# Startup of a fused attention and MoE layer kernel: tensor-engine warm-up, later row turning, row copies moved to the scalar engine, and rearranged startup waits

A Trainium2 kernel in raw Bass, reviewed for correctness before it was run.

## The reference

~~~python
import numpy as np
import jax
import jax.numpy as jnp
def _softmax(x, axis=-1):
    return jax.nn.softmax(x, axis=axis)
def _gelu(x):
    return jax.nn.gelu(x, approximate=True)
def _silu(x):
    return jax.nn.silu(x)
def _sigmoid(x):
    return jax.nn.sigmoid(x)
def _layernorm(x, axis=-1, eps=1e-05):
    m = jnp.mean(x, axis=axis, keepdims=True)
    v = jnp.var(x, axis=axis, keepdims=True)
    return (x - m) / jnp.sqrt(v + eps)
def _scatter_add(tgt, idx, src, axis=0):
    return tgt.at[idx].add(src)
def _segment_sum(src, seg, n):
    return jax.ops.segment_sum(src, seg, n)
kernel_name = 'mk_prb_d1_jaxref_r8_8176f8'
def setup_inputs(seed: int=0):
    np.random.seed(seed)
    _w = jnp.asarray
    def _L0_attn_setup():
        import jax, jax.numpy as jnp
        import numpy as np
        B, S, D, H, DH = (4, 256, 128, 16, 64)
        SCALE = 1.0 / DH ** 0.5
        LN_EPS = 1e-05
        def _layer_norm(x, gamma, beta):
            mu = jnp.mean(x, axis=-1, keepdims=True)
            var = jnp.mean(jnp.square(x - mu), axis=-1, keepdims=True)
            return gamma * (x - mu) * jax.lax.rsqrt(var + LN_EPS) + beta
        key = jax.random.key(seed)
        ks = jax.random.split(key, 5)
        h = jax.random.normal(ks[0], (B, S, D), dtype=jnp.float32)
        Wq = SCALE * jax.random.normal(ks[1], (D, H * DH), dtype=jnp.float32)
        Wk = SCALE * jax.random.normal(ks[2], (D, H * DH), dtype=jnp.float32)
        Wv = SCALE * jax.random.normal(ks[3], (D, H * DH), dtype=jnp.float32)
        Wo = SCALE * jax.random.normal(ks[4], (H * DH, D), dtype=jnp.float32)
        gamma = jnp.ones((D,), dtype=jnp.float32)
        beta = jnp.zeros((D,), dtype=jnp.float32)
        return {'h': h, 'Wq': Wq, 'Wk': Wk, 'Wv': Wv, 'Wo': Wo, 'gamma': gamma, 'beta': beta}
    _L0_attn_in = _L0_attn_setup()
    def _L0_ffn_setup():
        import jax, jax.numpy as jnp
        import numpy as np
        D_MODEL, D_FF, N_EXPERTS, TOP_K = (128, 256, 8, 2)
        B, S = (2, 256)
        key = jax.random.key(seed)
        ks = jax.random.split(key, 6)
        sd = 1.0 / np.sqrt(D_MODEL)
        sf = 1.0 / np.sqrt(D_FF)
        return {'x': jax.random.normal(ks[0], (B, S, D_MODEL), jnp.float32), 'router_w': jax.random.normal(ks[1], (N_EXPERTS, D_MODEL), jnp.float32) * sd, 'gate_w': jax.random.normal(ks[2], (N_EXPERTS, D_MODEL, D_FF), jnp.float32) * sd, 'gate_b': jnp.zeros((N_EXPERTS, D_FF), jnp.float32), 'up_w': jax.random.normal(ks[3], (N_EXPERTS, D_MODEL, D_FF), jnp.float32) * sd, 'up_b': jnp.zeros((N_EXPERTS, D_FF), jnp.float32), 'down_w': jax.random.normal(ks[4], (N_EXPERTS, D_FF, D_MODEL), jnp.float32) * sf, 'down_b': jnp.zeros((N_EXPERTS, D_MODEL), jnp.float32)}
    _L0_ffn_in = _L0_ffn_setup()
    _d = {'L0_attn_h': _L0_attn_in['h'], 'L0_attn_Wq': _L0_attn_in['Wq'], 'L0_attn_Wk': _L0_attn_in['Wk'], 'L0_attn_Wv': _L0_attn_in['Wv'], 'L0_attn_Wo': _L0_attn_in['Wo'], 'L0_attn_gamma': _L0_attn_in['gamma'], 'L0_attn_beta': _L0_attn_in['beta'], 'L0_ffn_router_w': _L0_ffn_in['router_w'], 'L0_ffn_gate_w': _L0_ffn_in['gate_w'], 'L0_ffn_gate_b': _L0_ffn_in['gate_b'], 'L0_ffn_up_w': _L0_ffn_in['up_w'], 'L0_ffn_up_b': _L0_ffn_in['up_b'], 'L0_ffn_down_w': _L0_ffn_in['down_w'], 'L0_ffn_down_b': _L0_ffn_in['down_b']}
    _x0 = _d['L0_attn_h']
    _d['L0_attn_h'] = jax.random.normal(jax.random.fold_in(jax.random.key(seed), 1), (4, 512, 128), dtype=_x0.dtype)
    del _x0
    return _d
def reference(L0_attn_h, L0_attn_Wq, L0_attn_Wk, L0_attn_Wv, L0_attn_Wo, L0_attn_gamma, L0_attn_beta, L0_ffn_router_w, L0_ffn_gate_w, L0_ffn_gate_b, L0_ffn_up_w, L0_ffn_up_b, L0_ffn_down_w, L0_ffn_down_b):
    def _L0_attn_ref(h, Wq, Wk, Wv, Wo, gamma, beta):
        import jax, jax.numpy as jnp
        import numpy as np
        B, S, D, H, DH = (4, 256, 128, 16, 64)
        SCALE = 1.0 / DH ** 0.5
        LN_EPS = 1e-05
        def _layer_norm(x, gamma, beta):
            mu = jnp.mean(x, axis=-1, keepdims=True)
            var = jnp.mean(jnp.square(x - mu), axis=-1, keepdims=True)
            return gamma * (x - mu) * jax.lax.rsqrt(var + LN_EPS) + beta
        b, s, d = h.shape
        q = (h @ Wq).reshape(b, s, H, DH)
        k = (h @ Wk).reshape(b, s, H, DH)
        v = (h @ Wv).reshape(b, s, H, DH)
        scores = jnp.einsum('bind,bjnd->bijn', q, k) * SCALE
        probs = jax.nn.softmax(scores, axis=2)
        attn_vec = jnp.einsum('bijn,bjnd->bind', probs, v).reshape(b, s, H * DH)
        attn_out = attn_vec @ Wo
        return _layer_norm(h + attn_out, gamma, beta)
    def _L0_ffn_ref(x, router_w, gate_w, gate_b, up_w, up_b, down_w, down_b):
        import jax, jax.numpy as jnp
        import numpy as np
        D_MODEL, D_FF, N_EXPERTS, TOP_K = (128, 256, 8, 2)
        B, S = (2, 256)
        b, s, d = x.shape
        xf = x.reshape(b * s, d)
        n = xf.shape[0]
        router_logits = xf @ router_w.T
        probs = jax.nn.softmax(router_logits, axis=-1)
        topv, topi = jax.lax.top_k(probs, TOP_K)
        mask = jnp.zeros_like(probs).at[jnp.arange(n)[:, None], topi].set(1.0)
        probs = probs * mask
        probs = probs / (probs.sum(axis=-1, keepdims=True) + 1e-09)
        g = jnp.einsum('nd,edf->nef', xf, gate_w) + gate_b
        u = jnp.einsum('nd,edf->nef', xf, up_w) + up_b
        h = jax.nn.silu(g) * u
        expert_out = jnp.einsum('nef,efd->ned', h, down_w) + down_b
        y = jnp.einsum('ne,ned->nd', probs, expert_out)
        return y.reshape(b, s, d)
    x = L0_attn_h
    xn = _layernorm(x, axis=-1)
    x = x + _L0_attn_ref(xn, L0_attn_Wq, L0_attn_Wk, L0_attn_Wv, L0_attn_Wo, L0_attn_gamma, L0_attn_beta) + _L0_ffn_ref(xn, L0_ffn_router_w, L0_ffn_gate_w, L0_ffn_gate_b, L0_ffn_up_w, L0_ffn_up_b, L0_ffn_down_w, L0_ffn_down_b)
    return x
_drawn_inputs = setup_inputs
def setup_inputs(seed=0):
    import zlib
    import numpy as np
    out = dict(_drawn_inputs(seed))
    spreads = {'L0_attn_gamma': (1.0, 0.2),
     'L0_attn_beta': (0.0, 0.1),
     'L0_ffn_gate_b': (0.0, 0.339),
     'L0_ffn_up_b': (0.0, 0.336),
     'L0_ffn_down_b': (0.0, 0.1)}
    factors = {}
    for name, (base, spread) in spreads.items():
        noise = np.random.default_rng([zlib.crc32(name.encode()), seed]).standard_normal(out[name].shape)
        drawn = base * np.exp(spread * noise) if base else spread * noise
        out[name] = jnp.asarray(drawn.astype(out[name].dtype))
    for name, factor in factors.items():
        out[name] = (out[name] * factor).astype(out[name].dtype)
    return out
~~~

## The kernel before

This version passed the check below.

Parts that the change does not touch are left out, as marked.

~~~python
from contextlib import ExitStack
import concourse.bass as bass
from concourse import mybir
ALU = mybir.AluOpType
ACT = mybir.ActivationFunctionType
AX = mybir.AxisListType
F32 = mybir.dt.float32
F32R = mybir.dt.float32r
P = 128
B, S, D = 4, 512, 128
T = B * S
NT = T // P
TB = S // P
DH = 64
NP = 8
E = 8
F = 256
NF = F // P
EPS = 1e-5
SCALE = DH ** -0.5
def layer_kernel(nc: bass.Bass, x, wq, wk, wv, wo, gamma, beta, router_w,
                 gate_w, gate_b, up_w, up_b, down_w, down_b, out):
    xr = x.rearrange("b (t p) d -> p (b t) d", p=P)
    outr = out.rearrange("b (t p) d -> p (b t) d", p=P)
    with ExitStack() as ctx:
        def sb(name, shape, dt=F32):
            return ctx.enter_context(nc.sbuf_tensor(name, shape, dt))
        def sem(name):
            return ctx.enter_context(nc.semaphore(name))
        ident = sb("ident", [P, P])
        ones = sb("ones", [P, P])
        ones_r = sb("ones_r", [P, P], F32R)
        pick = sb("pick", [P, TB])
        rest = sb("rest", [P, NT, D])
        xn = sb("xn", [P, NT, D])
        xt_hi = sb("xt_hi", [P, T], F32R)
        xt_lo = sb("xt_lo", [P, T], F32R)
        gb = sb("gb", [P, 2, D])
        prob = sb("prob", [P, NT, E])
        above = sb("above", [P, NT, E, E])[:, :, :, :]
        rank = sb("rank", [P, NT, E])[:, :, :]
        biast = sb("biast", [P, 2, E * NF])
        bias_now = sb("bias_now", [P, 2, 2, NF])
        down_bias = sb("down_bias", [E, D])
        small = sb("small", [P, 8, NT])
        stats = sb("stats", [P, NT, 6])
        mv = sb("mv", [P, NT, 2])
        stats2 = sb("stats2", [P, NT, 6])
        mv2 = sb("mv2", [P, NT, 2])
        rows = sb("rows", [P, 2, D])
        grow = sb("grow", [1, 2, D])
        rw_hi = sb("rw_hi", [P, E], F32R)
        rw_lo = sb("rw_lo", [P, E], F32R)
        wqk_hi = sb("wqk_hi", [P, 2, NP * P], F32R)
# ... lines 55 to 74 left out
        w_lo = [sb(f"w_lo{i}", [P, 2, F], F32R)[:, :, :] for i in range(2)]
        wd = [sb(f"wd{i}", [P, NF, D])[:, :, :] for i in range(2)]
        hid = [sb(f"hid{i}", [P, NF, S])[:, :, :] for i in range(2)]
        gated = [sb(f"gated{c}", [P, S])[:, :] for c in range(NF)]
        probt = sb("probt", [E, S])[:, :]
        raw = probs[:, 1, :, :, :].rearrange("p k h s -> p (k h s)")
        wqk = raw[:, 0:2 * NP * P].rearrange("p (a n) -> p a n", a=2)
        wv_in = raw[:, 2 * NP * P:3 * NP * P]
        bias_rows, router_rows = rows[0:2 * E * NF, 0, :], rows[0:E, 1, :]
        psum = ctx.enter_context(nc.psum_tensor("psum", [P, 8, 512], F32))
        sc_bank, mx_bank = 0, 4
# ... lines 86 to 90 left out
        turn_bank = 5
        rows_bank = 3
        gate_bank, down_bank, probt_bank = 0, 4, 6
        x_loaded = [sem(f"x_loaded{b}") for b in range(B)]
# ... lines 95 to 97 left out
        wo_loaded = sem("wo_loaded")
        const_made = sem("const_made")
        pick_made = sem("pick_made")
        wv_rounded = sem("wv_rounded")
        wv_split = sem("wv_split")
        wqk_rounded = sem("wqk_rounded")
        w_split = sem("w_split")
        w_split_all = sem("w_split_all")
        stat_step = sem("stat_step")
        var_ready = sem("var_ready")
        var_log = sem("var_log")
        root_ready = sem("root_ready")
        xn_ready = sem("xn_ready")
        xt_turned = sem("xt_turned")
        xt_hi_ready = sem("xt_hi_ready")
        xt_lo_ready = sem("xt_lo_ready")
        rows_turned = sem("rows_turned")
        rows_kept = sem("rows_kept")
        logits_ready = sem("logits_ready")
        logits_kept = sem("logits_kept")
# ... lines 118 to 162 left out
        UNITS = NP * B
        LAST = UNITS - 1
        def slice_of(u):
# ... lines 166 to 168 left out
            if j < TB:
                return (TB * b + j, 1) if b else None
            return (TB * (b + 1) + j - TB, 0) if b + 1 < B else None
        def slices_before(u):
            return 2 * TB + sum(slice_of(i) is not None for i in range(u))
        def v_needed(u):
            b, pair = u // NP, u % NP
            return NP * b + (2 * TB if pair >= TB or b == 0 else TB)
        def share_bank(u):
            return 7 if u < LAST - 1 else 6
        block = ctx.enter_context(nc.Block())
        @block.tensor
        def _(pe):
            def turn(b, bank):
                for k in range(TB):
                    pe.wait_ge(xn_ready, TB * b + k + 1)
                    mm = pe.transpose(psum[:, bank, P * k:P * k + P], xn[:, TB * b + k, :], ident[:, :])
                mm.then_inc(xt_turned, 1)
            def turn_rows():
                pe.wait_ge(rows_loaded, 96)
                n = 2 * E * NF
                pe.transpose(psum[:, rows_bank, 0:n], bias_rows, ident[0:n, 0:n])
                pe.transpose(psum[:, rows_bank, 64:64 + E], router_rows, ident[0:E, 0:E])
                for a in range(2):
                    mm = pe.matmul(psum[:, rows_bank, 128 + D * a:128 + D * a + D], ones[0:1, :], grow[:, a, :],
                                   start=True, stop=True)
                mm.then_inc(rows_turned, 1)
            def project_v(t, half, bank):
                cols, tok = slice(512 * half, 512 * half + 512), slice(P * t, P * t + P)
                o = psum[:, bank, :]
                pe.matmul(o, xt_hi[:, tok], wv_hi[:, cols], start=True, stop=False)
                pe.matmul(o, xt_hi[:, tok], wv_lo[:, cols], start=False, stop=False)
                pe.matmul(o, xt_lo[:, tok], wv_hi[:, cols], start=False, stop=True).then_inc(v_ready, 1)
            def route_logits(b, bank):
                pe.wait_ge(xt_lo_ready, b + 1)
                for t in range(TB * b, TB * b + TB):
                    at = E * (t % TB)
                    o, tok = psum[:, bank, at:at + E], slice(P * t, P * t + P)
                    pe.matmul(o, xt_hi[:, tok], rw_hi[:, :], start=True, stop=False)
                    pe.matmul(o, xt_hi[:, tok], rw_lo[:, :], start=False, stop=False)
                    mm = pe.matmul(o, xt_lo[:, tok], rw_hi[:, :], start=False, stop=True)
                mm.then_inc(logits_ready, 1)
            def project(u):
                b, pair = u // NP, u % NP
                tok, cols = slice(S * b, S * b + S), slice(P * pair, P * pair + P)
                if pair == 0:
                    pe.wait_ge(xt_lo_ready, b + 1)
                if u == 0:
                    pe.wait_ge(w_split, 2)
                if u == 2:
                    pe.wait_ge(w_split_all, 1)
                for which, bank in ((1, k_bank), (0, q_bank)):
                    o = psum[:, bank, :]
                    if u >= 3:
                        pe.wait_ge(*((o_copied, u - 2) if which else (inv_ready, 2 * u - 5)))
                    elif u >= 1:
                        pe.wait_ge(lo_ready, 2 * u - which)
                    pe.matmul(o, wqk_hi[:, which, cols], xt_hi[:, tok], start=True, stop=False)
                    pe.matmul(o, wqk_lo[:, which, cols], xt_hi[:, tok], start=False, stop=False)
                    pe.matmul(o, wqk_hi[:, which, cols], xt_lo[:, tok], start=False, stop=True).then_inc(qk_ready, 1)
            def scores_for_max(u, qt):
                par = u % 2
                if qt == 0:
                    pe.wait_ge(hi_ready, 2 * u + 2)
                else:
                    pe.wait_ge(top_ready, 4 * u + qt)
                for h in range(2):
                    of = slice(DH * h, DH * h + DH)
                    mm = pe.matmul(psum[:, mx_bank + h, :], q_hi[of, par, P * qt:P * qt + P], k_hi[of, par, :],
                                   start=True, stop=True)
                mm.then_inc(top_scores, 1)
            def turn_max(u):
                pe.wait_ge(top_ready, 4 * u + 4)
                pe.transpose(turned, q_top[:, u % 2, :], ident[:, :]).then_inc(top_turned, 1)
            def scores(u, kt):
                par, keys = u % 2, slice(P * kt, P * kt + P)
                for n, (of_k, of_q) in enumerate(((k_hi, q_hi), (k_lo, q_hi), (k_hi, q_lo))):
                    for h in range(2):
                        of = slice(DH * h, DH * h + DH)
                        pe.matmul(psum[:, sc_bank + 2 * (kt % 2) + h, :], of_k[of, par, keys], of_q[of, par, :],
                                  start=(n == 0), stop=False)
            def scores_shift(u, kt):
                for h in range(2):
                    of = slice(DH * h, DH * h + DH)
                    mm = pe.matmul(psum[:, sc_bank + 2 * (kt % 2) + h, :], ones_r[of, :], shift[of, u % 2, :],
                                   start=False, stop=True)
                mm.then_inc(scores_ready, 1)
            def values(u, kt):
# ... lines 257 to 263 left out
            def denominators(u):
# ... lines 265 to 267 left out
                for h in range(2):
                    mm = pe.matmul(den_psum[DH * h:DH * h + DH, :], ones[:, 0:DH], psums[:, u % 2, h, :],
                                   start=True, stop=True)
                mm.then_inc(den_ready, 1)
            def last_denominators():
# ... lines 273 to 280 left out
            def output_share(u):
                pe.wait_ge(o_ready, u + 1)
                bank = share_bank(u)
                for t in range(TB):
                    mm = pe.matmul(psum[:, bank, P * t:P * t + P], o_norm[:, P * t:P * t + P],
                                   wo_sb[:, u % NP, :], start=True, stop=True)
                mm.then_inc(wo_ready, 1)
            def unit(u):
                more = u + 1 < UNITS
                pe.wait_ge(lo_ready, 2 * u + 2)
                pe.wait_ge(*((probs_ready, 4 * u - 1) if u else (v_kept, 2 * TB)))
                scores(u, 0)
                if u:
# ... lines 294 to 298 left out
                if 3 <= u <= 5:
                    pe.wait_ge(xt_lo_ready, u - 1)
                if u == 0 or 6 <= u <= 8:
                    pe.wait_ge(logits_kept, u - 4 if u else 1)
                if more:
                    scores_for_max(u + 1, 0)
# ... lines 305 to 344 left out
            def routed_bias(b):
# ... lines 346 to 348 left out
                for k in range(TB):
                    mm = pe.matmul(psum[:, probt_bank + 1, P * k:P * k + P], probt[:, P * k:P * k + P],
                                   down_bias[:, :], start=True, stop=True)
                mm.then_inc(bias_ready, 1)
            def gate_up(e, par, blk, c, first):
                step = 8 * e + 2 * blk + c
                if not (first and blk == 0):
                    pe.wait_ge(hid_ready, step - 1)
                tok, f = slice(S * blk, S * blk + S), slice(P * c, P * c + P)
                for which in range(2):
                    o = psum[:, gate_bank + 2 * c + which, :]
                    pe.matmul(o, w_hi[par][:, which, f], xt_hi[:, tok], start=True, stop=False)
                    pe.matmul(o, w_lo[par][:, which, f], xt_hi[:, tok], start=False, stop=False)
                    mm = pe.matmul(o, w_hi[par][:, which, f], xt_lo[:, tok], start=False, stop=True)
                mm.then_inc(gate_ready, 1)
            def down(e, par, blk, first):
                n = 4 * e + blk
                pe.wait_ge(hid_ready, 2 * n + 2)
                if not (first and blk < 2):
                    pe.wait_ge(y_added, 4 * n - 4)
                for t in range(TB):
                    for c in range(NF):
                        mm = pe.matmul(psum[:, down_bank + blk % 2, P * t:P * t + P],
                                       hid[blk % 2][:, c, P * t:P * t + P], wd[par][:, c, :],
                                       start=(c == 0), stop=(c == NF - 1))
                mm.then_inc(down_ready, 1)
            def expert(e, par, first):
                pe.wait_ge(w_parted, 2 * e + 2)
                for blk in range(B):
                    for c in range(NF):
                        gate_up(e, par, blk, c, first)
                    if blk:
                        down(e, par, blk - 1, first)
                    elif not first:
                        down(e - 1, 1 - par, B - 1, False)
            pe.wait_ge(const_made, 3)
            turn_rows()
            turn(0, turn_bank)
            project(0)
            for t in range(TB):
                scores_for_max(0, t)
                if t == 0:
                    pe.wait_ge(wv_split, 2)
                for half in range(2):
                    n = 2 * t + half
                    if n == rows_bank:
                        pe.wait_ge(rows_kept, 4)
                    if n >= 4:
                        pe.wait_ge(v_kept, n - 3)
                    project_v(t, half, n % 4)
            turn_max(0)
            project(1)
            route_logits(0, turn_bank)
            for u in range(UNITS):
                unit(u)
            pe.wait_ge(o_copied, LAST)
            pe.wait_ge(probs_ready, 4 * LAST + 4)
            for kt in range(TB):
                values(LAST, kt)
            last_denominators()
            pe.wait_ge(o_copied, LAST + 1)
            output_share(LAST - 1)
            pe.wait_ge(w_parted, 2)
            gate_up(0, 0, 0, 0, True)
            gate_up(0, 0, 0, 1, True)
            gate_up(0, 0, 1, 0, True)
            gate_up(0, 0, 1, 1, True)
            pe.wait_ge(share_copied, LAST)
            output_share(LAST)
            down(0, 0, 0, True)
            for blk in range(2, B):
                for c in range(NF):
                    gate_up(0, 0, blk, c, True)
                down(0, 0, blk - 1, True)
            pe.wait_ge(w_parted, 4)
            pe.wait_ge(prob_ready, 1)
            pe.wait_ge(share_copied, LAST + 1)
            pe.wait_ge(inv_ready, 2 * LAST + 2)
            for blk in range(B):
                for c in range(NF):
                    gate_up(1, 1, blk, c, False)
                turn_prob(blk)
                down(*((1, 1, blk - 1) if blk else (0, 0, B - 1)), False)
                routed_bias(blk)
            with pe.Fori(1, E // 2) as twice:
                for par in range(2):
                    expert(2 * twice + par, par, False)
            down(E - 1, 1, B - 1, False)
        @block.scalar
        def _(act):
            def inverse_root(g, n):
                act.wait_ge(var_ready, n)
                act.activation(small[:, 1, g], small[:, 0, g], ACT.Ln).then_inc(var_log, 1)
                act.wait_ge(var_log, 1 if n == 1 else 2)
                act.activation(small[:, 2, g], small[:, 1, g], ACT.Exp, scale=-0.5).then_inc(root_ready, 1)
            def round_wv(half):
                cols = slice(512 * half, 512 * half + 512)
                act.activation(wv_hi[:, cols], wv_in[:, cols], ACT.Copy).then_inc(wv_rounded, 1)
            def copy_xt(b, bank):
                act.wait_ge(xt_turned, b + 1)
                act.activation(xt_hi[:, S * b:S * b + S], psum[:, bank, :], ACT.Copy).then_inc(xt_hi_ready, 1)
            def keep_v(n, t, half, bank):
                act.wait_ge(v_ready, n + 1)
                act.activation(v_now[:, t % TB, 512 * half:512 * half + 512], psum[:, bank, :], ACT.Copy)\
                   .then_inc(v_kept, 1)
            def keep_logits(b, bank):
                act.wait_ge(logits_ready, b + 1)
                act.activation(prob[:, TB * b:TB * b + TB, :].rearrange("p t e -> p (t e)"),
                               psum[:, bank, 0:TB * E], ACT.Copy).then_inc(logits_kept, 1)
            def upper(u):
                par = u % 2
                act.wait_ge(qk_ready, 2 * u + 1)
                act.activation(k_hi[:, par, :], psum[:, k_bank, :], ACT.Copy).then_inc(hi_ready, 1)
                act.wait_ge(qk_ready, 2 * u + 2)
                act.activation(q_hi[:, par, :], psum[:, q_bank, :], ACT.Copy).then_inc(hi_ready, 1)
            def copy_output(u):
                act.wait_ge(pv_done, u + 1)
                act.activation(o_raw[:, u % 2, :], o_psum, ACT.Copy).then_inc(o_copied, 1)
            def guess_inverse(u):
                act.wait_ge(den_ready, u + 1)
                act.activation(guess[:, :], den_psum, ACT.Ln).then_inc(log_ready, 1)
                act.wait_ge(log_ready, u + 1)
                act.activation(guess[:, :], guess[:, :], ACT.Exp, scale=-1.0).then_inc(guess_ready, 1)
            def copy_share(u):
                act.wait_ge(wo_ready, u + 1)
                if u >= 1:
                    act.wait_ge(added, u)
                act.activation(share[:, :], psum[:, share_bank(u), :], ACT.Copy).then_inc(share_copied, 1)
            def exponent(u, kt):
                act.wait_ge(scores_ready, 4 * u + kt + 1)
# ... lines 479 to 500 left out
                if u + 2 < UNITS:
                    upper(u + 2)
                if 2 <= u <= 4:
                    copy_xt(u - 1, turn_bank)
                if 5 <= u <= 7:
                    keep_logits(u - 4, turn_bank)
                if u == 1:
                    inverse_root(slice(TB, NT), 4)
            def gate(e, par, blk, c):
                step = 8 * e + 2 * blk + c
                act.wait_ge(gate_ready, step + 1)
                if not (isinstance(e, int) and e == 0 and blk == 0):
                    act.wait_ge(hid_ready, step - 1)
                act.activation(gated[c], psum[:, gate_bank + 2 * c, :], ACT.Silu,
                               bias=bias_now[:, par, 0, c:c + 1]).then_inc(silu_ready, 1)
            def expert(e, par):
                act.wait_ge(bias_set, e + 1)
                for blk in range(B):
                    for c in range(NF):
                        gate(e, par, blk, c)
            act.dma_start(wv_in, wv).then_inc(wv_loaded, 16)
            act.preload_act_table_set("natural_log_exp_and_others")
            inverse_root(slice(0, TB), 1)
            act.wait_ge(wv_loaded, 16)
            round_wv(0)
            round_wv(1)
            copy_xt(0, turn_bank)
            upper(0)
            act.wait_ge(wqk_loaded, 32)
            act.activation(wqk_hi[:, :, 2 * P:], wqk[:, :, 2 * P:], ACT.Copy).then_inc(wqk_rounded, 1)
            for n in range(2 * TB):
                keep_v(n, n // 2, n % 2, n % 4)
            upper(1)
            keep_logits(0, turn_bank)
            for u in range(UNITS):
                unit(u)
            copy_output(LAST)
            guess_inverse(LAST)
            copy_share(LAST - 1)
            act.wait_ge(bias_set, 1)
            for blk in range(B):
                for c in range(NF):
                    gate(0, 0, blk, c)
                if blk == 1:
                    copy_share(LAST)
            act.wait_ge(bias_set, 2)
            for blk in range(B):
                for c in range(NF):
                    gate(1, 1, blk, c)
                act.wait_ge(probt_turned, blk + 1)
                if blk:
                    act.wait_ge(bias_ready, blk)
                act.activation(probt, psum[0:E, probt_bank, :], ACT.Copy).then_inc(probt_kept, 1)
                if blk == 2:
                    act.wait_ge(base_var, 1)
                    act.activation(small[:, 1, :], small[:, 0, :], ACT.Sqrt).then_inc(base_root, 1)
            with act.Fori(1, E // 2) as twice:
# ... lines 558 to 560 left out
        def _(dve):
# ... lines 562 to 568 left out
                dve.wait_ge(stat_step, step)
                for t in range(TB * b, TB * b + TB):
                    dve.bn_aggr(mv[:, t, :], stats[:, t, :]).then_inc(stat_step, 1)
                step += TB
                dve.wait_ge(stat_step, step)
                g = slice(TB * b, TB * b + TB)
                dve.tensor_scalar(small[:, 0, g], mv[:, g, 1], EPS, None, ALU.add).then_inc(var_ready, 1)
            def roots(g, n):
                nonlocal step
                dve.wait_ge(root_ready, n)
                for out, a, b in ((3, 2, 2), (3, 3, 0), (3, None, None), (2, 2, 3)):
                    if a is None:
                        dve.tensor_scalar(small[:, 3, g], small[:, 3, g], -0.5, 1.5, ALU.mult, ALU.add)\
                           .then_inc(stat_step, 1)
                    else:
                        dve.tensor_tensor(small[:, out, g], small[:, a, g], small[:, b, g], ALU.mult)\
                           .then_inc(stat_step, 1)
                    step += 1
                    dve.wait_ge(stat_step, step)
            def norm(b):
                for t in range(TB * b, TB * b + TB):
                    dve.scalar_tensor_tensor(out=xn[:, t, :], in0=rest[:, t, :], scalar=mv[:, t, 0:1],
                                             in1=small[:, 2, t:t + 1].to_broadcast([P, D]),
                                             op0=ALU.subtract, op1=ALU.mult).then_inc(xn_ready, 1)
            def lower_xt(b, bank):
                dve.wait_ge(xt_hi_ready, b + 1)
                dve.tensor_tensor(xt_lo[:, S * b:S * b + S], psum[:, bank, :],
                                  xt_hi[:, S * b:S * b + S].bitcast(F32), ALU.subtract).then_inc(xt_lo_ready, 1)
            def keep_rows():
                dve.wait_ge(rows_turned, 1)
                dve.tensor_copy(biast[:, :, :].rearrange("p a n -> p (a n)"), psum[:, rows_bank, 0:2 * E * NF])\
                   .then_inc(rows_kept, 1)
                dve.tensor_copy(rw_hi[:, :], psum[:, rows_bank, 64:64 + E]).then_inc(rows_kept, 1)
                dve.tensor_copy(gb[:, :, :].rearrange("p a n -> p (a n)"), psum[:, rows_bank, 128:128 + 2 * D])\
                   .then_inc(rows_kept, 1)
                dve.wait_ge(rows_kept, 3)
                dve.tensor_tensor(rw_lo[:, :], psum[:, rows_bank, 64:64 + E], rw_hi[:, :].bitcast(F32), ALU.subtract)\
                   .then_inc(rows_kept, 1)
            def route_shift():
                dve.wait_ge(logits_kept, B)
                dve.tensor_reduce(small[:, 4, :], prob[:, :, :], AX.X, ALU.max).then_inc(route_step, 1)
                dve.wait_ge(route_step, 1)
                top = small[:, 4, :].unsqueeze(2).to_broadcast([P, NT, E])
                dve.tensor_tensor(prob[:, :, :], prob[:, :, :], top, ALU.subtract).then_inc(shifted, 1)
            inv = small[:, 6, :].unsqueeze(2).to_broadcast([P, NT, E])
            def route_softmax():
                dve.wait_ge(exp_ready, 1)
                dve.tensor_reduce(small[:, 5, :], prob[:, :, :], AX.X, ALU.add).then_inc(route_step, 1)
                dve.wait_ge(route_step, 2)
                dve.reciprocal(small[:, 6, :], small[:, 5, :]).then_inc(route_step, 1)
                dve.wait_ge(route_step, 3)
                dve.tensor_tensor(prob[:, :, :], prob[:, :, :], inv, ALU.mult).then_inc(route_step, 1)
            def route_compare():
                dve.wait_ge(route_step, 4)
                for k in range(E):
                    for lo, hi, op in ((0, k + 1, ALU.is_gt), (k + 1, E, ALU.is_ge)):
                        if hi > lo:
                            other = prob[:, :, k:k + 1].to_broadcast([P, NT, hi - lo])
                            dve.tensor_tensor(above[:, :, lo:hi, k], other, prob[:, :, lo:hi], op)\
                               .then_inc(route_step, 1)
            compared = 4 + 2 * E - 1
            def route_rank():
                dve.wait_ge(route_step, compared)
# ... lines 632 to 661 left out
            def set_shift(u):
                dve.wait_ge(top_turned, u + 1)
                dve.tensor_tensor(shift[:, u % 2, :].rearrange("p (t q) -> p t q", t=TB),
                                  turned.unsqueeze(1).to_broadcast([P, TB, P]),
                                  pick[:, :].unsqueeze(2).to_broadcast([P, TB, P]), ALU.mult).then_inc(shift_ready, 1)
            def invert(u):
                dve.wait_ge(guess_ready, u + 1)
# ... lines 669 to 710 left out
            def set_bias(e, par):
                if not isinstance(e, int) or e:
                    dve.wait_ge(silu_ready, 8 * e)
                dve.tensor_scalar(bias_now[:, par, :, :], biast[:, :, bass.ds(NF * e, NF)], 0.0, None, ALU.add)\
                   .then_inc(bias_set, 1)
                dve.wait_ge(bias_set, e + 1)
            def multiply(e, par, blk, c):
                step = 8 * e + 2 * blk + c
                dve.wait_ge(silu_ready, step + 1)
                if not (isinstance(e, int) and e == 0 and blk < 2):
                    dve.wait_ge(down_ready, 4 * e + blk - 1)
                dve.scalar_tensor_tensor(out=hid[blk % 2][:, c, :], in0=psum[:, gate_bank + 2 * c + 1, :],
                                         scalar=bias_now[:, par, 1, c:c + 1], in1=gated[c], op0=ALU.add, op1=ALU.mult)\
                   .then_inc(hid_ready, 1)
            def add_expert(e, blk, first=False):
                n = 4 * e + blk
                dve.wait_ge(down_ready, n + 1)
                if isinstance(e, int) and e == 1:
                    dve.wait_ge(bias_kept, blk + 1)
                for k in range(TB):
# ... lines 731 to 736 left out
            def expert(e, par, between=None):
                set_bias(e, par)
                for blk in range(B):
                    for c in range(NF):
                        multiply(e, par, blk, c)
                    if blk:
                        add_expert(e, blk - 1, isinstance(e, int) and e == 0)
                    else:
                        add_expert(e - 1, B - 1, isinstance(e, int) and e == 1)
                    if between:
                        between(blk)
            def base_variances(b, done):
                g = slice(TB * b, TB * b + TB)
                dve.wait_ge(added, NP * b + NP)
                for t in range(TB * b, TB * b + TB):
                    dve.bn_stats(stats2[:, t, :], xn[:, t, :]).then_inc(base_step, 1)
                dve.wait_ge(base_step, done + TB)
                for t in range(TB * b, TB * b + TB):
                    dve.bn_aggr(mv2[:, t, :], stats2[:, t, :]).then_inc(base_step, 1)
                dve.wait_ge(base_step, done + 2 * TB)
                return done + 2 * TB
            variances(0)
            roots(slice(0, TB), 1)
            norm(0)
            dve.wait_ge(wqk_loaded, 32)
            dve.tensor_copy(wqk_hi[:, :, 0:2 * P], wqk[:, :, 0:2 * P]).then_inc(w_split, 1)
            dve.wait_ge(w_split, 1)
            dve.tensor_tensor(wqk_lo[:, :, 0:2 * P], wqk[:, :, 0:2 * P], wqk_hi[:, :, 0:2 * P].bitcast(F32),
                              ALU.subtract).then_inc(w_split, 1)
            keep_rows()
            lower_xt(0, turn_bank)
            lower(0)
            dve.wait_ge(pick_made, 2)
            for t in range(TB):
                maximum(0, t)
            set_shift(0)
            lower(1)
            for u in range(UNITS):
                unit(u)
            dve.wait_ge(prob_ready, 1)
            set_bias(0, 0)
            invert(LAST)
            invert_more(LAST)
            done = 0
            for blk in range(B):
                for c in range(NF):
                    multiply(0, 0, blk, c)
                if blk:
                    add_expert(0, blk - 1, True)
                if blk >= 2:
                    done = base_variances(blk - 2, done)
            def between(blk):
                nonlocal done
                add_routed_bias(blk)
                if blk < 2:
                    done = base_variances(blk + 2, done)
                if blk == 1:
                    dve.tensor_scalar(small[:, 0, :], mv2[:, :, 1], EPS, None, ALU.add).then_inc(base_var, 1)
                if blk == 3:
                    dve.wait_ge(base_root, 1)
                    done = reciprocal_root(dve, small, slice(0, NT), base_step, done)
            expert(1, 1, between)
            with dve.Fori(1, E // 2) as twice:
                for par in range(2):
# ... lines 801 to 809 left out
        def _(pool):
# ... lines 811 to 840 left out
            def unit(u):
                if u >= 2:
                    normalise(u - 2)
                if u >= 1:
                    other_sums(u - 1)
                first_sums(u)
                if u >= 2:
                    add_share(u - 2)
            def split(twice, par, first):
                e = 2 * twice + par
                pool.wait_ge(w_loaded[par], 48 * twice + 48)
                if not first:
                    pool.wait_ge(gate_ready, 8 * e - 8)
                pool.tensor_tensor(w_hi[par], w_in[par], ones[:, 0:1].unsqueeze(2).to_broadcast([P, 2, F]), ALU.mult)\
                    .then_inc(w_parted, 1)
                pool.wait_ge(w_parted, 2 * e + 1)
                pool.tensor_tensor(w_lo[par], w_in[par], w_hi[par].bitcast(F32), ALU.subtract).then_inc(w_parted, 1)
            pool.memset(ident[:, :], 0.0).then_inc(const_made, 1)
            pool.memset(ones[:, :], 1.0).then_inc(const_made, 1)
            pool.wait_ge(const_made, 2)
            pool.affine_select(out=ident[:, :], in_=ident[:, :], compare_op=ALU.not_equal, fill=1.0,
                               base=0, pattern=[[-1, P]], channel_multiplier=1).then_inc(const_made, 1)
            pool.memset(ones_r[:, :].bitcast(F32), 1.0).then_inc(const_made, 1)
            pool.memset(q_top[:, :, :], 0.0).then_inc(const_made, 1)
            pool.wait_ge(const_made, 5)
            pool.tensor_tensor(pick[:, :], ident[:, 0:TB], ident[:, DH:DH + TB], ALU.add).then_inc(pick_made, 1)
            pool.wait_ge(pick_made, 1)
            pool.tensor_scalar(pick[:, :], pick[:, :], -1.0, None, ALU.mult).then_inc(pick_made, 1)
            pool.wait_ge(xn_ready, TB)
            for half in range(2):
                cols = slice(512 * half, 512 * half + 512)
                pool.wait_ge(wv_rounded, half + 1)
                pool.tensor_tensor(wv_lo[:, cols], wv_in[:, cols], wv_hi[:, cols].bitcast(F32), ALU.subtract)\
                    .then_inc(wv_split, 1)
            pool.wait_ge(wqk_rounded, 1)
            pool.tensor_tensor(wqk_lo[:, :, 2 * P:], wqk[:, :, 2 * P:], wqk_hi[:, :, 2 * P:].bitcast(F32), ALU.subtract)\
                .then_inc(w_split_all, 1)
            split(0, 0, True)
            for u in range(UNITS):
                unit(u)
            normalise(LAST - 1)
            add_share(LAST - 1)
            normalise(LAST)
            add_share(LAST)
            split(0, 1, True)
            with pool.Fori(1, E // 2) as twice:
                for par in range(2):
                    split(twice, par, False)
            pool.wait_ge(base_step, 2 * NT + 5)
            for n, (by, op) in enumerate(((mv2[:, :, 0:1], ALU.subtract), (small[:, 2, :].unsqueeze(2), ALU.mult),
                                          (gb[:, 0:1, :], ALU.mult), (gb[:, 1:2, :], ALU.add))):
                if n:
                    pool.wait_ge(normed, n)
                pool.tensor_tensor(xn[:, :, :], xn[:, :, :], by.to_broadcast([P, NT, D]), op).then_inc(normed, 1)
        @block.sync
        def _(sp):
            def load_expert(e, par):
# ... lines 898 to 905 left out
            sp.dma_start(wqk[:, 1, :], wk).then_inc(wqk_loaded, 16)
            sp.dma_start(rows[0:E * NF, 0, :], gate_b.rearrange("e (c p) -> (e c) p", p=P))\
              .then_inc(rows_loaded, 16)
            sp.dma_start(rows[E * NF:2 * E * NF, 0, :], up_b.rearrange("e (c p) -> (e c) p", p=P))\
              .then_inc(rows_loaded, 16)
            sp.dma_start(router_rows, router_w).then_inc(rows_loaded, 16)
# ... lines 912 to 942 left out
_INS = ['L0_attn_h', 'L0_attn_Wq', 'L0_attn_Wk', 'L0_attn_Wv', 'L0_attn_Wo', 'L0_attn_gamma', 'L0_attn_beta',
        'L0_ffn_router_w', 'L0_ffn_gate_w', 'L0_ffn_gate_b', 'L0_ffn_up_w', 'L0_ffn_up_b', 'L0_ffn_down_w',
        'L0_ffn_down_b']
_OUTS = [((4, 512, 128), 'float32')]
def kernel(**inputs):
# ... lines 948 to 953 left out
    for name in _INS:
        a = _np.ascontiguousarray(inputs[name])
        arrays[f"in_{name}_dram"] = a
        args.append(nc.dram_tensor(f"in_{name}_dram", a.shape, _mybir.dt.from_np(a.dtype), kind="ExternalInput").ap())
    for i, (shape, dtype) in enumerate(_OUTS):
        dt = _mybir.dt.from_np(_np.dtype(dtype))
        args.append(nc.dram_tensor(f"out_{i}_dram", shape, dt, kind="ExternalOutput").ap())
# ... lines 961 to 965 left out
~~~

## The change

The change shortens the time before the first attention unit. Eighteen throwaway matmuls on `ones_r` warm the tensor engine while inputs load. The first projection starts as soon as the high part of the transposed input is ready and waits for the low part only at the matmul that uses it. The bias, router and gamma/beta rows are turned after that projection and copied out by ScalarE instead of VectorE, and several startup waits are narrowed or moved next to their consumers.

~~~diff
--- before.py
+++ after.py
@@ -16,8 +16,9 @@
 E = 8
 F = 256
 NF = F // P
 EPS = 1e-5
+WARM = 18
 SCALE = DH ** -0.5
 def layer_kernel(nc: bass.Bass, x, wq, wk, wv, wo, gamma, beta, router_w,
                  gate_w, gate_b, up_w, up_b, down_w, down_b, out):
     xr = x.rearrange("b (t p) d -> p (b t) d", p=P)
@@ -211,9 +212,9 @@
             def project(u):
                 b, pair = u // NP, u % NP
                 tok, cols = slice(S * b, S * b + S), slice(P * pair, P * pair + P)
                 if pair == 0:
-                    pe.wait_ge(xt_lo_ready, b + 1)
+                    pe.wait_ge(*((xt_lo_ready, b + 1) if u else (xt_hi_ready, 1)))
                 if u == 0:
                     pe.wait_ge(w_split, 2)
                 if u == 2:
                     pe.wait_ge(w_split_all, 1)
@@ -224,8 +225,10 @@
                     elif u >= 1:
                         pe.wait_ge(lo_ready, 2 * u - which)
                     pe.matmul(o, wqk_hi[:, which, cols], xt_hi[:, tok], start=True, stop=False)
                     pe.matmul(o, wqk_lo[:, which, cols], xt_hi[:, tok], start=False, stop=False)
+                    if u == 0 and which:
+                        pe.wait_ge(xt_lo_ready, 1)
                     pe.matmul(o, wqk_hi[:, which, cols], xt_lo[:, tok], start=False, stop=True).then_inc(qk_ready, 1)
             def scores_for_max(u, qt):
                 par = u % 2
                 if qt == 0:
@@ -380,18 +383,21 @@
                     if blk:
                         down(e, par, blk - 1, first)
                     elif not first:
                         down(e - 1, 1 - par, B - 1, False)
-            pe.wait_ge(const_made, 3)
-            turn_rows()
+            pe.wait_ge(const_made, 4)
+            for _ in range(WARM):
+                pe.matmul(psum[:, 2, :], ones_r[:, :], ones_r[:, :].unsqueeze(1).to_broadcast([P, TB, P]),
+                          start=True, stop=True)
             turn(0, turn_bank)
             project(0)
+            turn_rows()
             for t in range(TB):
                 scores_for_max(0, t)
-                if t == 0:
-                    pe.wait_ge(wv_split, 2)
                 for half in range(2):
                     n = 2 * t + half
+                    if t == 0:
+                        pe.wait_ge(wv_split, half + 1)
                     if n == rows_bank:
                         pe.wait_ge(rows_kept, 4)
                     if n >= 4:
                         pe.wait_ge(v_kept, n - 3)
@@ -443,8 +449,15 @@
                 act.activation(small[:, 2, g], small[:, 1, g], ACT.Exp, scale=-0.5).then_inc(root_ready, 1)
             def round_wv(half):
                 cols = slice(512 * half, 512 * half + 512)
                 act.activation(wv_hi[:, cols], wv_in[:, cols], ACT.Copy).then_inc(wv_rounded, 1)
+            def keep_rows():
+                act.wait_ge(rows_turned, 1)
+                act.activation(biast[:, :, :].rearrange("p a n -> p (a n)"), psum[:, rows_bank, 0:2 * E * NF], ACT.Copy)\
+                   .then_inc(rows_kept, 1)
+                act.activation(rw_hi[:, :], psum[:, rows_bank, 64:64 + E], ACT.Copy).then_inc(rows_kept, 1)
+                act.activation(gb[:, :, :].rearrange("p a n -> p (a n)"), psum[:, rows_bank, 128:128 + 2 * D], ACT.Copy)\
+                   .then_inc(rows_kept, 1)
             def copy_xt(b, bank):
                 act.wait_ge(xt_turned, b + 1)
                 act.activation(xt_hi[:, S * b:S * b + S], psum[:, bank, :], ACT.Copy).then_inc(xt_hi_ready, 1)
             def keep_v(n, t, half, bank):
@@ -525,8 +538,9 @@
             round_wv(0)
             round_wv(1)
             copy_xt(0, turn_bank)
             upper(0)
+            keep_rows()
             act.wait_ge(wqk_loaded, 32)
             act.activation(wqk_hi[:, :, 2 * P:], wqk[:, :, 2 * P:], ACT.Copy).then_inc(wqk_rounded, 1)
             for n in range(2 * TB):
                 keep_v(n, n // 2, n % 2, n % 4)
@@ -593,15 +607,9 @@
             def lower_xt(b, bank):
                 dve.wait_ge(xt_hi_ready, b + 1)
                 dve.tensor_tensor(xt_lo[:, S * b:S * b + S], psum[:, bank, :],
                                   xt_hi[:, S * b:S * b + S].bitcast(F32), ALU.subtract).then_inc(xt_lo_ready, 1)
-            def keep_rows():
-                dve.wait_ge(rows_turned, 1)
-                dve.tensor_copy(biast[:, :, :].rearrange("p a n -> p (a n)"), psum[:, rows_bank, 0:2 * E * NF])\
-                   .then_inc(rows_kept, 1)
-                dve.tensor_copy(rw_hi[:, :], psum[:, rows_bank, 64:64 + E]).then_inc(rows_kept, 1)
-                dve.tensor_copy(gb[:, :, :].rearrange("p a n -> p (a n)"), psum[:, rows_bank, 128:128 + 2 * D])\
-                   .then_inc(rows_kept, 1)
+            def keep_router_rest():
                 dve.wait_ge(rows_kept, 3)
                 dve.tensor_tensor(rw_lo[:, :], psum[:, rows_bank, 64:64 + E], rw_hi[:, :].bitcast(F32), ALU.subtract)\
                    .then_inc(rows_kept, 1)
             def route_shift():
@@ -762,14 +770,15 @@
             dve.tensor_copy(wqk_hi[:, :, 0:2 * P], wqk[:, :, 0:2 * P]).then_inc(w_split, 1)
             dve.wait_ge(w_split, 1)
             dve.tensor_tensor(wqk_lo[:, :, 0:2 * P], wqk[:, :, 0:2 * P], wqk_hi[:, :, 0:2 * P].bitcast(F32),
                               ALU.subtract).then_inc(w_split, 1)
-            keep_rows()
             lower_xt(0, turn_bank)
             lower(0)
-            dve.wait_ge(pick_made, 2)
             for t in range(TB):
                 maximum(0, t)
+                if t == 0:
+                    keep_router_rest()
+            dve.wait_ge(pick_made, 2)
             set_shift(0)
             lower(1)
             for u in range(UNITS):
                 unit(u)
@@ -865,9 +874,9 @@
             pool.wait_ge(const_made, 5)
             pool.tensor_tensor(pick[:, :], ident[:, 0:TB], ident[:, DH:DH + TB], ALU.add).then_inc(pick_made, 1)
             pool.wait_ge(pick_made, 1)
             pool.tensor_scalar(pick[:, :], pick[:, :], -1.0, None, ALU.mult).then_inc(pick_made, 1)
-            pool.wait_ge(xn_ready, TB)
+            pool.wait_ge(w_split, 2)
             for half in range(2):
                 cols = slice(512 * half, 512 * half + 512)
                 pool.wait_ge(wv_rounded, half + 1)
                 pool.tensor_tensor(wv_lo[:, cols], wv_in[:, cols], wv_hi[:, cols].bitcast(F32), ALU.subtract)\
~~~

## The check

The check is the build for the chip, then a run in the instruction-level simulator with its race detector on. The run must end, and the outputs must be finite and agree with the reference within bounds. The ways it can end:

A. it passes
B. a data race: two accesses to the same memory (SBUF, PSUM or DRAM) that nothing orders, a PSUM bank conflict among them
C. a semaphore race: a wait that different increments can meet, or an increment or clear that is not ordered with a wait and can change what the wait sees
D. deadlock or hang: instructions wait on each other for ever, whether the build finds the cycle, the simulator stops, or the run times out
E. NaN or inf turns up in an output or on the way
F. wrong values: finite, but they differ from the reference by more than the check allows
G. a read of memory that was never written or still holds another tile's data, or an access out of bounds
H. the build refuses the kernel: no space, an operand or instruction that the hardware rules do not allow, or a check of the builder such as low-precision accumulation
I. the chip stops the program with an error

## The review, before the run

**Memory that Pool initialises (`q_top`, `ones_r`, `pick`).** Pool's startup order is `ident`, `ones`, the select, `ones_r` (`const_made` 4), then `pool.memset(q_top[:, :, :], 0.0)` (`const_made` 5). It then waits for 5 and makes `pick`.
- PE now waits `const_made, 4`. That covers `ident`, `ones` and `ones_r`, but not `q_top`.
- `maximum(u, qt)` is left out of the listing. Its result must go into `q_top`, since `turn_max` waits `top_ready, 4 * u + 4` and then transposes all of `q_top[:, u % 2, :]`. The unwritten columns need the memset's zeros.
- Before the change, `dve.wait_ge(pick_made, 2)` stood ahead of the four `maximum(0, t)` calls. Because Pool waits for `const_made` 5 before making `pick`, that wait also ordered the `q_top` memset before VectorE's first write.
- The wait now stands after the loop, which is enough for `set_shift` reading `pick` but not obviously for `q_top`.

**Other paths from the memset to `maximum(0, 0)`.**
- It follows `scores_for_max(0, 0)`. Before that, PE has waited on `const_made` 4, `xn_ready`, `xt_hi_ready`, `w_split`, `xt_lo_ready`, `rows_loaded` and `hi_ready`.
- Those come from VectorE, ScalarE and DMA, apart from `const_made`, which stops one increment short.
- ScalarE up to `upper(0)` waits on `var_ready`, `var_log`, `wv_loaded`, `xt_turned` and `qk_ready`, none of them from Pool.
- PE's first wait on a later Pool instruction is `pe.wait_ge(wv_split, half + 1)`, which comes after `scores_for_max(0, 0)`.
- So `maximum(0, 1)` onward and `turn_max(0)` are ordered after the memset, but `maximum(0, 0)` is not.
- In time the memset finishes long before, so values would be right. The Trainium skill's architecture overview says engines synchronise only through semaphores, and none links these two writes. A wait inside the hidden body of `maximum` would close this.

**Warm-up bank.** Nobody reads the warm-up output in bank 2. Its next writer is `project_v` with n = 2, on PE and with `start=True`. The broadcast right operand has 4 × 128 = 512 columns, one bank. A three-dimensional moving operand against a flat output is a small builder risk.

**Split wait in `project(0)`.** The `which == 1` pass runs first and waits `xt_lo_ready, 1` before any `xt_lo` read, which covers the second pass too. Banks 4 and 5 are rewritten by `scores_for_max` only after this wait, so VectorE has finished reading `turn_bank`. The values of `k_bank` and `q_bank` are not shown; their reuse waits suggest banks away from 5.

**Rows.** `rows_kept` gets three increments from ScalarE, then one from VectorE after `wait_ge(rows_kept, 3)`. PE waits for 4 before writing bank 3 at n = 3. The same waits order `biast` for VectorE and `rw_hi` and `rw_lo` for PE. `gb` reaches Pool through `base_step`. Safe.

**`wv_split` by halves.** Half 0 reads columns 0–511 after value 1, and half 1 reads the rest after value 2. Safe.

**Deadlock.** ScalarE's `keep_rows` precedes `wqk_rounded` and `keep_v`, and `keep_router_rest` needs only those copies and `maximum(0, 0)`. Pool's `w_split, 2` comes from VectorE before any Pool-dependent wait. No cycle found.

**Numerics.** The row copies keep the same values and output dtypes, and `xt_hi` already uses the same ScalarE copy to F32R. Safe.

**Least trusted place:** the `dve.wait_ge(pick_made, 2)` moved below the `maximum(0, t)` loop, which leaves two writes to `q_top` from Pool and VectorE unordered.

Chances: A 17%, B 75%, C 1%, D 2%, E 0.5%, F 1%, G 1%, H 2%, I 0.5%.

Forecast: B

## The result

The version failed with a data race.

~~~text
RaceCondition: Single-core race (core 0)
WRITE(q_top) without proper synchronization with prior op WRITE(q_top) which is Pool instruction #10, but this WRITE is only synchronized with Pool instructions through #9.
Prior Instruction I-5821 :  PL Memset out=[dt.float32@q_top_set:[[256, 128], [1, 256]]] mode=Const constant=0  update:S[const_made]++1
Current Instruction I-4439 : DVE TensorReduce wait:S[top_scores]>=1 out=[dt.float32@q_top_set:[[256, 128], [64, 2]]] in=[dt.float32@psum_set+2048:[[4096, 128], [512, 2], [1, 512]]] op=AluOpType.max axis=AxisListType.X  update:S[top_ready]++1
~~~

## The repair

A later version passed the same check. Against the failing version:

~~~diff
--- before.py
+++ after.py
@@ -767,23 +767,23 @@
             roots(slice(0, TB), 1)
             norm(0)
             dve.wait_ge(wqk_loaded, 32)
             dve.tensor_copy(wqk_hi[:, :, 0:2 * P], wqk[:, :, 0:2 * P]).then_inc(w_split, 1)
             dve.wait_ge(w_split, 1)
             dve.tensor_tensor(wqk_lo[:, :, 0:2 * P], wqk[:, :, 0:2 * P], wqk_hi[:, :, 0:2 * P].bitcast(F32),
                               ALU.subtract).then_inc(w_split, 1)
             lower_xt(0, turn_bank)
             lower(0)
+            dve.wait_ge(pick_made, 2)
             for t in range(TB):
                 maximum(0, t)
                 if t == 0:
                     keep_router_rest()
-            dve.wait_ge(pick_made, 2)
             set_shift(0)
             lower(1)
             for u in range(UNITS):
                 unit(u)
             dve.wait_ge(prob_ready, 1)
             set_bias(0, 0)
             invert(LAST)
             invert_more(LAST)
             done = 0
~~~

## Which parts matter

Each of these was run through the same check:

- only the part of the repair at lines 776 to 776 (from `for t in range(TB):`) of the failing version: passed the check
- only the part of the repair at lines 780 to 780 (from `dve.wait_ge(pick_made, 2)`) of the failing version: failed with a data race, as before

## Why

**The fault.** `q_top` has two startup writers on different engines. Pool zeroes all of it with `pool.memset(q_top[:, :, :], 0.0).then_inc(const_made, 1)`. VectorE then writes the per-tile maxima into it in `maximum(0, t)`. After the change, nothing orders the first of those writes after the memset.

**What ordered them before.** Pool's program order is the `q_top` memset (fifth `const_made` increment), then `pool.wait_ge(const_made, 5)`, then the two instructions that make `pick` and raise `pick_made` to 2. VectorE ran `dve.wait_ge(pick_made, 2)` ahead of the `maximum(0, t)` loop. That wait names `pick`, which `set_shift` reads, but it also carried the ordering for `q_top`. The change moved it below the loop.

**How the message arises.** The current instruction is a VectorE TensorReduce with `wait:S[top_scores]>=1` and output `[[256, 128], [64, 2]]`, printed without an offset. That is two columns, 64 apart, at the start of `q_top`, which is `maximum(0, 0)`. The memset's output `[[256, 128], [1, 256]]` covers the whole tensor, so the two overlap.

In the code shown, the only route from Pool to this reduce runs through PE. PE waits `const_made, 4`, which the memset of `ones_r` satisfies, and the `q_top` memset is the very next Pool instruction. PE's next wait on later Pool work, `pe.wait_ge(wv_split, half + 1)`, comes in PE's order after `scores_for_max(0, 0)`, whose last matmul raises `top_scores` to 1. Hence "only synchronized with Pool instructions through #9" while the memset is #10. The numbers fit #9 being the `ones_r` memset, though the message does not name it.

From `t = 1` on, `top_scores` is raised after PE has passed `wv_split`, and Pool increments `wv_split` after the memset. Those maxima are ordered, and only the first trip is exposed.

**The repair.** It inserts `dve.wait_ge(pick_made, 2)` before `for t in range(TB):` and deletes the copy below the loop.
- The insertion alone passed the check, so it is the whole cure.
- The deletion alone failed with the same data race. In the full repair it only drops a wait that has become redundant.

The insertion is a real ordering, not a way to quiet the checker. `pick_made` cannot reach 2 until Pool has itself waited for `const_made` 5, the memset's own increment.

**Lines with no part in it.** The full repair leaves the rest of the change in place and passes: the 18 warm-up matmuls, the later `turn_rows()`, the ScalarE `keep_rows`, the split waits in `project(0)`, the per-half `wv_split` waits and Pool's `w_split, 2`. Moving `keep_router_rest()` inside the loop is harmless too.

**Not settled.** Raising PE's wait to `const_made, 5` should order the memset before `top_scores` as well, but that was not run. Nor is it shown what the outputs would have been had the failing run gone on.

## On a chip

The Trainium skill's architecture overview says that engines run in parallel and synchronise only through semaphores, so on a chip nothing would hold the VectorE write behind the memset, and a late memset would replace the first tile's maxima with zeros. By the code's order Pool issues that memset right after the one PE waits for, while VectorE must first see loads, warm-up matmuls, a projection and copies, so the bad order looks unlikely in practice. No chip run is shown.

## The review in hindsight

The forecast was right, and the review named the moved wait and the pair of writes that the tool then reported. The deciding step was asking what else the moved `pick_made` wait protected, then listing every Pool-originated wait that reaches `maximum(0, 0)`. It found that `const_made, 4` "stops one increment short" and that `wv_split` comes only after `scores_for_max(0, 0)`. It also limited the exposure correctly to the first trip.

The body of `maximum` is left out, and the review said that a wait inside it could close the gap. The tool's line shows the reduce waiting on `top_scores` alone.

One small flaw: "In time the memset finishes long before, so values would be right" is stated as fact. It is an inference from instruction order, with no timing shown.

## What to carry to other kernels

Before moving a wait later, list every earlier instruction of the signalling engine that it covers, not just the buffer in the semaphore's name. Here a wait named for `pick` was also the only order between a memset of `q_top` and its next writer. When several initialisations count up one semaphore, check that each consumer's wait value includes the increment of the buffer it touches, and check the first loop trip separately, because later trips may be ordered by other waits.
